# A change to a kernel

A Trainium2 kernel in raw Bass. Each change is traced through the code before it is run; then its result is given, and at the end why.

## The inputs

From the reference program:

~~~python
kernel_name = 'mk_adj_resnorm_d4_adj_r2_b6daa0'
~~~

The reference program's inputs, by name, type and shape:

~~~text
x: float32 [32, 256, 384]
adj: bool [32, 256, 256]
L0_gnn_W: float32 [12, 384, 32]
L0_gnn_b: float32 [32]
L0_gnn_w_src: float32 [12, 32, 1]
L0_gnn_w_dst: float32 [12, 32, 1]
L0_gnn_H_w: float32 [384, 384]
L0_gnn_H_b: float32 [384]
L1_gnn_Wq: float32 [384, 384]
L1_gnn_bq: float32 [384]
L1_gnn_Wk: float32 [384, 384]
L1_gnn_bk: float32 [384]
L1_gnn_Wv: float32 [384, 384]
L1_gnn_bv: float32 [384]
L1_gnn_Wf: float32 [384, 384]
L1_gnn_bf: float32 [384]
L2_gnn_Wq: float32 [384, 384]
L2_gnn_bq: float32 [384]
L2_gnn_Wk: float32 [384, 384]
L2_gnn_bk: float32 [384]
L2_gnn_Wv: float32 [384, 384]
L2_gnn_bv: float32 [384]
L2_gnn_Wf: float32 [384, 384]
L2_gnn_bf: float32 [384]
L3_gnn_Wq: float32 [384, 384]
L3_gnn_bq: float32 [384]
L3_gnn_Wk: float32 [384, 384]
L3_gnn_bk: float32 [384]
L3_gnn_Wv: float32 [384, 384]
L3_gnn_bv: float32 [384]
L3_gnn_Wf: float32 [384, 384]
L3_gnn_bf: float32 [384]
~~~

## The kernel

This version passes the check below. Parts that the changes do not touch are left out, as marked.

~~~python
import concourse.bass as bass
from concourse import mybir
from contextlib import ExitStack
F32 = mybir.dt.float32
F32R = mybir.dt.float32r
BF16 = mybir.dt.bfloat16
U8 = mybir.dt.uint8
ALU = mybir.AluOpType
ACT = mybir.ActivationFunctionType
P = 128
B, N, D = 32, 256, 384
NT = N // P
DC = D // P
HALVES = B // 2
EPS = 1e-5
GAT_HEADS, GAT_DIM = 12, 32
HEADS, HEAD_DIM = 6, 64
LAYERS = 3
NEG = -9000000000000000.0
MASKED_GAT = -1e30
BIG = 3e38
START = 4
def at(per_unit, half, u, n):
    return half * (2 * per_unit) + (u * per_unit + n + START)
def start(eng, *sems):
    for s in sems:
        eng.sem_inc(s, START)
def f32(ap):
    return ap.bitcast(F32)
def every_slot(eng, first, slot):
    last = first + (HALVES - 1)
# ... lines 32 to 34 left out
        half = first + pair
# ... lines 36 to 39 left out
def behind(cur, prev, heads, j, lag):
    unit, h = (cur, j - lag) if j >= lag else (prev, j - lag + heads)
    return (*unit, h) if unit else None
def held(eng, sem, value, passed):
    eng.wait_ge(sem, value)
    eng.sem_inc(passed, 1)
def product(pe, out, a, b, first=True, last=True):
    pe.matmul(out, a[1], b[0], start=first, stop=False)
    pe.matmul(out, a[0], b[1], start=False, stop=False)
    return pe.matmul(out, a[0], b[0], start=False, stop=last)
def gat_phase(nc, x, adj, y, w, w_sd, b_row, hb_rows, ident_dram, sel_dram, fold_dram):
    STEPS = 9
    GROUPS = GAT_HEADS // 2
    with ExitStack() as ctx:
        def sb(name, shape, dt=F32):
            return ctx.enter_context(nc.sbuf_tensor("g_" + name, shape, dt))
        def sem(name):
            return ctx.enter_context(nc.semaphore("g_" + name))
# ... lines 58 to 69 left out
        sel = sb("sel", [P, 2, GAT_HEADS])
        fold = sb("fold", [P, 2 * GAT_DIM])
        sel_dst = sb("sel_dst", [P, GAT_HEADS, P], F32R)
        sel_src = sb("sel_src", [P, GAT_HEADS, N], F32R)
        half_neg = sb("half_neg", [P, NT])
        xt_hi, xt_lo = sb("xt_hi", [P, DC, N], F32R), sb("xt_lo", [P, DC, N], F32R)
        th = sb("th", [P, NT, D])
        tt_hi, tt_lo = sb("tt_hi", [P, DC, N], F32R), sb("tt_lo", [P, DC, N], F32R)
        sd = [sb(f"sd{p}", [P, N], F32R) for p in range(2)]
        h_split = [sb(f"h_split{p}", [P, NT, GAT_HEADS, P], F32R) for p in range(2)]
        gate = [sb(f"gate{p}", [P, NT, D]) for p in range(2)]
        v_sb = sb("v", [P, 3, NT, N])
        exps = sb("exps", [P, 4, NT, N])
# ... lines 83 to 85 left out
        pt_hi, pt_lo = sb("pt_hi", [P, 3, NT, N], F32R), sb("pt_lo", [P, 3, NT, N], F32R)
        ct = [sb(f"ct{p}", [P, GROUPS, N]) for p in range(2)]
        cx = sb("cx", [P, NT, D])
        ce = sb("ce", [P, NT, D])
# ... lines 90 to 92 left out
        mv = sb("mv", [P, NT, 2])
        var = sb("var", [P, NT])
        rstd = sb("rstd", [P, NT])
        out_sb = [sb(f"out{p}", [P, NT, D]) for p in range(2)]
        z_ps = [ctx.enter_context(nc.psum_tensor(f"g_z{i}", [P, NT, N], F32)) for i in range(2)]
        pt_ps = [ctx.enter_context(nc.psum_tensor(f"g_pt{i}", [P, NT, N], F32)) for i in range(2)]
        cx_ps = [ctx.enter_context(nc.psum_tensor(f"g_cx{i}", [P, 512], F32)) for i in range(2)]
        pj_ps = [ctx.enter_context(nc.psum_tensor(f"g_pj{i}", [P, 512], F32)) for i in range(2)]
        passed = sem("passed")
        x_loaded = [sem(f"x_loaded{p}") for p in range(2)]
        stored = [sem(f"stored{p}") for p in range(2)]
        consts_loaded = sem("consts_loaded")
        consts_ready, zeros_ready, half_ready = sem("consts_ready"), sem("zeros_ready"), sem("half_ready")
        w_hi_done, w_split, hb_ready = sem("w_hi_done"), sem("w_split"), sem("hb_ready")
        mask_ready, x_share, x_used = sem("mask_ready"), sem("x_share"), sem("x_used")
        pj_made = sem("pj_made")
        pj_hi = sem("pj_hi")
        hi_copied = sem("hi_copied")
        pj_read = sem("pj_read")
        back_made, back_read = sem("back_made"), sem("back_read")
        scores, lrelu, maxed = sem("scores"), sem("lrelu"), sem("maxed")
        exped, inverted = sem("exped"), sem("inverted")
        transposed, pt_hi_done, pt_split = sem("transposed"), sem("pt_hi_done"), sem("pt_split")
        contexts, ctx_read, ctx_bias, ctx_min, ctx_exp, elu_done = (
            sem("contexts"), sem("ctx_read"), sem("ctx_bias"), sem("ctx_min"), sem("ctx_exp"), sem("elu_done"))
        gate_done = sem("gate_done")
        gated, summed, bn, aggr = sem("gated"), sem("summed"), sem("bn"), sem("aggr")
        var_eps, rstd_done, ln_done = sem("var_eps"), sem("rstd_done"), sem("ln_done")
        X, H, TT, G, SD, LAST = 0, 2, 4, 6, 7, 8
        ALL = tuple(range(DC))
        PE_PLAN = {0: [(X, ALL)], 1: [], 2: [(X + 1, ALL)], 3: [(H, (0, 1))], 4: [(H, (2,))], 5: [(H + 1, (0, 1))], 6: [(H + 1, (2,))],
                   7: [(TT, ALL)], 8: [(TT + 1, ALL), (G, (0,))], 9: [(G, (1, 2))], 10: [(SD, ALL)], 11: [(LAST, ALL)]}
        PLAN = {j: k for j, made in PE_PLAN.items() for k, chunks in made if DC - 1 in chunks}
        BACK_PLAN = {4: 0, 5: 1}
        BANK = {X: 0, X + 1: 1, H: 2, H + 1: 4, TT: 6, TT + 1: 7, G: 8, SD: 9, LAST: 10}
        HI_STEPS = {H: 1, H + 1: 2, SD: 3}
        READ_STEPS = {X: 1, X + 1: 2, H: 3, H + 1: 4, TT: 5, TT + 1: 6, SD: 7}
        COPY_STEPS = {X: 1, X + 1: 2, TT: 3, TT + 1: 4}
        T_LAG, C_LAG = 2, 4
        def step(half, u, k):
            return at(STEPS, half, u, k)
        def reads(half, u, k):
            return at(len(READ_STEPS), half, u, READ_STEPS[k])
        def pj_bank(u, k):
            return pj_ps[(u + 1 + BANK[k]) % 2]
        def back_bank(u):
            return pj_ps[u % 2]
        block = ctx.enter_context(nc.Block())
        @block.sync
        def _(sp):
            def load(half, u):
                s = half * 2 + u
                sp.dma_start(x_sb[u][:, :, :], x[bass.ds(s, 1), :, :].rearrange("o (t p) d -> p (o t) d", p=P)).then_inc(x_loaded[u], 16)
                sp.dma_start(adj_sb[u][:, :, :], adj[bass.ds(s, 1), :, :].rearrange("o (t p) d -> p (o t) d", p=P)).then_inc(x_loaded[u], 16)
            def store(half, u):
                held(sp, ln_done, at(NT, half, u, NT), passed)
                sp.dma_start(y[bass.ds(half * 2 + u, 1), :, :].rearrange("o (t p) d -> p (o t) d", p=P), out_sb[u][:, :, :]).then_inc(stored[u], 16)
            start(sp, *stored)
            load(0, 0)
            for tile, source in ((ident, ident_dram), (sel, sel_dram), (fold, fold_dram), (w_stage, w), (sd_stage, w_sd), (hb_stage, hb_rows)):
                sp.dma_start(tile[:], source).then_inc(consts_loaded, 16)
            sp.dma_start(b_sb[:, :], b_row.partition_broadcast(P)).then_inc(consts_loaded, 16)
            load(0, 1)
            def load_again(half, u):
                held(sp, x_used, at(1, half, u, 1), passed)
                load(half + 1, u)
            load_again(0, 0)
            load_again(0, 1)
            store(0, 0)
            with sp.Fori(0, HALVES - 2) as i:
                load_again(i + 1, 0)
                store(i, 1)
                load_again(i + 1, 1)
                store(i + 1, 0)
            store(HALVES - 2, 1)
            store(HALVES - 1, 0)
            store(HALVES - 1, 1)
            for u in range(2):
                sp.wait_ge(stored[u], 16 * HALVES + START)
        @block.gpsimd
        def _(pool):
            start(pool, mask_ready, x_share, x_used, ctx_bias, summed, rstd_done, var_eps, ln_done)
            pool.memset(half_neg[:, :], -0.5).then_inc(half_ready, 1)
            for p in range(2):
                pool.memset(f32(h_split[p][:, :, :, :]), 0.0).then_inc(zeros_ready, 1)
            def make_mask(half, u, prev):
                if prev:
                    pool.wait_ge(scores, at(GAT_HEADS, *prev, GAT_HEADS))
                held(pool, x_loaded[u], half * 32 + 32, passed)
                pool.tensor_scalar(mask[u][:, :, :], adj_sb[u][:, :, :], -1.0, -MASKED_GAT, ALU.add, ALU.mult).then_inc(mask_ready, 1)
            def inverse_std(half, u, eps):
                held(pool, aggr, at(NT, half, u, NT), passed)
                pool.tensor_scalar(var[:, :], mv[:, :, 1], eps, None, ALU.add).then_inc(var_eps, 1)
                pool.wait_ge(var_eps, at(1, half, u, 1))
                pool.tensor_tensor(rstd[:, :], var[:, :], half_neg[:, :], ALU.pow).then_inc(rstd_done, 1)
            def add_bias(half, u):
                for t in range(NT):
                    pool.wait_ge(back_read, at(NT, half, u, t + 1))
                    last = pool.tensor_tensor(cx[:, t, :], cx[:, t, :], b_sb[:, :], ALU.add)
                last.then_inc(ctx_bias, 1)
            def total(half, u):
                held(pool, gated, at(1, half, u, 1), passed)
                pool.tensor_tensor(mix[:, :, :], mix[:, :, :], residual[u][:, :, :], ALU.add).then_inc(summed, 1)
            def share_of_x(half, u):
                pool.wait_ge(summed, at(1, half, u, -1))
                held(pool, gate_done, at(NT, half, u, NT), passed)
                pool.tensor_scalar(residual[u][:, :, :], gate[u][:, :, :], -1.0, 3.0, ALU.mult, ALU.add).then_inc(x_share, 1)
                pool.wait_ge(x_share, at(1, half, u, 1))
                pool.tensor_tensor(residual[u][:, :, :], residual[u][:, :, :], x_sb[u][:, :, :], ALU.mult).then_inc(x_used, 1)
            def layer_norm(half, u):
                pool.wait_ge(stored[u], half * 16 + START)
                held(pool, rstd_done, at(1, half, u, 1), passed)
                for t in range(NT):
                    pool.tensor_scalar(out_sb[u][:, t, :], mix[:, t, :], mv[:, t, 0:1], rstd[:, t:t + 1], ALU.subtract, ALU.mult).then_inc(ln_done, 1)
            def slot(cur, nxt, prev):
                for j in range(GAT_HEADS):
                    if nxt and j == 2:
                        make_mask(*nxt, prev)
                    if cur and j == 4:
                        share_of_x(*cur)
                    if prev and j == 6:
                        add_bias(*prev)
                    if prev and j == 9:
                        total(*prev)
                    if prev and j == 11:
                        inverse_std(*prev, 4 * EPS)
                        layer_norm(*prev)
            pool.wait_ge(half_ready, 1)
            every_slot(pool, 0, slot)
        def parts(u, t):
            g = h_split[u][:, t, :, :].rearrange("p (c b) n -> p c (b n)", b=2)
            firsts = (0, P + 2 * GAT_DIM)
            return [(g[:, :, f:f + GAT_DIM], g[:, :, f + GAT_DIM:f + 2 * GAT_DIM]) for f in firsts]
        @block.scalar
        def _(act):
            start(act, pj_hi, lrelu, exped, pt_hi_done, ctx_read, ctx_exp, gate_done)
            act.wait_ge(consts_loaded, 7 * 16)
            for m in range(2):
                act.activation(w_hi[:, m], w_stage[:, m], ACT.Identity).then_inc(w_hi_done, 1)
            act.activation(sd_hi[:, :, :], sd_stage[:, :, :], ACT.Identity).then_inc(w_hi_done, 1)
            act.activation(hb_hi[:, :], hb_stage[:, :], ACT.Identity).then_inc(w_hi_done, 1)
            act.wait_ge(w_hi_done, 4)
            act.activation(hb[0:32, :], hb_hi[0:32, :], ACT.Identity)
            act.activation(ones[:, :], hb_stage[:, 0:P], ACT.Identity, scale=0.0, bias=1.0).then_inc(hb_ready, 1)
            act.wait_ge(zeros_ready, 2)
            def hi_of_step(half, u, k, prev):
                ps = pj_bank(u, k)
                act.wait_ge(pj_made, step(half, u, k) + 1)
                if k == SD:
                    act.activation(sd[u][:, :], ps[:, 0:N], ACT.Identity).then_inc(pj_hi, 1)
                    return
                t = k - H
                act.activation(th[:, t, :], ps[:, 0:D], ACT.Tanh)
                src = ps[:, 0:D].rearrange("p (c b e) -> p c b e", b=2, e=GAT_DIM)
                if prev:
                    act.wait_ge(contexts, at(GAT_HEADS, *prev, GAT_HEADS))
                for b, (hi, _) in enumerate(parts(u, t)):
                    last = act.activation(hi, src[:, :, b, :], ACT.Identity)
                last.then_inc(pj_hi, 1)
            def gate_tanh(half, u, k):
                t = 0 if k == G else 1
                act.wait_ge(x_used, at(1, half, u, -1))
                act.wait_ge(gated, at(1, half, u, -1))
                act.wait_ge(pj_made, step(half, u, k) + 1)
                act.activation(gate[u][:, t, :], pj_bank(u, k)[:, 0:D], ACT.Tanh, scale=0.5).then_inc(gate_done, 1)
            def slot(cur, nxt, prev):
                for j in range(GAT_HEADS):
                    if cur:
                        act.wait_ge(scores, at(GAT_HEADS, *cur, j + 1))
                        act.wait_ge(exped, at(GAT_HEADS, *cur, j - 2))
                        act.activation(v_sb[:, j % 3], z_ps[j % 2][:, :, :], ACT.Relu, scale=-0.8).then_inc(lrelu, 1)
                    if head := behind(cur, prev, GAT_HEADS, j, 1):
                        half, u, h = head
                        act.wait_ge(maxed, at(GAT_HEADS, half, u, h + 1))
                        act.wait_ge(transposed, at(GAT_HEADS, half, u, h - 3))
                        for t in range(NT):
                            last = act.activation(exps[:, h % 4, t, :], v_sb[:, h % 3, t, :], ACT.Exp, scale=-1.0,
                                                  bias=nmax[:, u, h, t:t + 1], accum_out=sums[:, u, h, t:t + 1])
                        last.then_inc(exped, 1)
                    if nxt and PLAN.get(j) in HI_STEPS:
                        hi_of_step(*nxt, PLAN[j], prev)
                    if head := behind(cur, prev, GAT_HEADS, j, T_LAG):
                        half, u, h = head
                        act.wait_ge(transposed, at(GAT_HEADS, half, u, h + 1))
                        act.wait_ge(contexts, at(GAT_HEADS, half, u, h - 2))
                        act.activation(pt_hi[:, h % 3], pt_ps[h % 2][:, :, :], ACT.Identity).then_inc(pt_hi_done, 1)
                    head = behind(cur, prev, GAT_HEADS, j, C_LAG)
                    if head and head[2] % 2 == 1:
                        half, u, h = head
                        c = h // 2
                        act.wait_ge(contexts, at(GAT_HEADS, half, u, h + 1))
                        act.activation(ct[u][:, c, :], cx_ps[c % 2][:, 0:N], ACT.Identity).then_inc(ctx_read, 1)
                    if prev and j == 8:
                        act.wait_ge(ctx_min, at(1, *prev, 1))
                        act.activation(ce[:, :, :], ce[:, :, :], ACT.Exp).then_inc(ctx_exp, 1)
                    if nxt and PLAN.get(j) in (G, LAST):
                        gate_tanh(*nxt, PLAN[j])
            every_slot(act, 0, slot)
        @block.vector
        def _(dve):
            start(dve, pj_read, hi_copied, back_read, maxed, inverted, pt_split, ctx_min, elu_done, gated, bn, aggr)
            dve.wait_ge(consts_loaded, 7 * 16)
            dve.tensor_copy(ident_bf[:, :], ident[:, :])
            dve.tensor_copy(sel_dst[:, :, :], sel[:, 0, :].unsqueeze(2).to_broadcast([P, GAT_HEADS, P]))
            dve.tensor_copy(sel_src[:, :, :], sel[:, 1, :].unsqueeze(2).to_broadcast([P, GAT_HEADS, N])).then_inc(consts_ready, 1)
            for m in range(2):
                dve.wait_ge(w_hi_done, m + 1)
                dve.tensor_tensor(w_lo[:, m], w_stage[:, m], f32(w_hi[:, m]), ALU.subtract).then_inc(w_split, 1)
            dve.wait_ge(w_hi_done, 3)
            dve.tensor_tensor(sd_lo[:, :, :], sd_stage[:, :, :], f32(sd_hi[:, :, :]), ALU.subtract).then_inc(w_split, 1)
            dve.wait_ge(w_hi_done, 4)
            dve.tensor_tensor(hb[32:64, :], hb_stage[32:64, :], f32(hb_hi[32:64, :]), ALU.subtract).then_inc(w_split, 1)
            def lo_of_step(half, u, k):
                ps = pj_bank(u, k)
                if k in COPY_STEPS:
                    hi, lo, first = (xt_hi, xt_lo, X) if k < H else (tt_hi, tt_lo, TT)
                    cols = slice((k - first) * P, (k - first + 1) * P)
                    src = ps[:, 0:D].rearrange("p (c n) -> p c n", c=DC)
                    dve.wait_ge(pj_made, step(half, u, k) + 1)
                    dve.tensor_copy(hi[:, :, cols], src).then_inc(hi_copied, 1)
                    dve.wait_ge(hi_copied, at(len(COPY_STEPS), half, u, COPY_STEPS[k]))
                    dve.tensor_tensor(lo[:, :, cols], src, f32(hi[:, :, cols]), ALU.subtract).then_inc(pj_read, 1)
                    return
                dve.wait_ge(pj_hi, at(len(HI_STEPS), half, u, HI_STEPS[k]))
                if k in (H, H + 1):
                    src = ps[:, 0:D].rearrange("p (c b e) -> p c b e", b=2, e=GAT_DIM)
                    for b, (hi, lo) in enumerate(parts(u, k - H)):
                        last = dve.tensor_tensor(lo, src[:, :, b, :], f32(hi), ALU.subtract)
                    last.then_inc(pj_read, 1)
                elif k == SD:
                    for q in (1, 3):
                        rows = slice(32 * q, 32 * q + 32)
                        last = dve.tensor_tensor(sd[u][rows, :], ps[rows, 0:N], f32(sd[u][rows, :]), ALU.subtract)
                    last.then_inc(pj_read, 1)
            def invert(half, u):
                dve.wait_ge(exped, at(GAT_HEADS, half, u, GAT_HEADS))
                dve.reciprocal(recs[:, u, :, :], sums[:, u, :, :]).then_inc(inverted, 1)
            def divide(half, u, t):
                dve.wait_ge(inverted, at(1, half, u, 1))
                dve.wait_ge(back_made, at(NT, half, u, t + 1))
                dve.tensor_tensor(cx[:, t, :].rearrange("p (h e) -> p h e", e=GAT_DIM),
                                  back_bank(u)[:, 0:D].rearrange("p (h e) -> p h e", e=GAT_DIM),
                                  recs[:, u, :, t].unsqueeze(2).to_broadcast([P, GAT_HEADS, GAT_DIM]), ALU.mult).then_inc(back_read, 1)
            def elu_argument(half, u):
                dve.wait_ge(ctx_bias, at(1, half, u, 1))
                dve.tensor_scalar(ce[:, :, :], cx[:, :, :], 0.0, None, ALU.min).then_inc(ctx_min, 1)
            def elu_and_gate(half, u):
                dve.wait_ge(ctx_exp, at(1, half, u, 1))
                dve.scalar_tensor_tensor(cx[:, :, :], ce[:, :, :], -1.0, cx[:, :, :], ALU.add, ALU.max).then_inc(elu_done, 1)
                dve.wait_ge(elu_done, at(1, half, u, 1))
                dve.wait_ge(ln_done, at(NT, half, u, 0))
                dve.scalar_tensor_tensor(mix[:, :, :], gate[u][:, :, :], 1.0, cx[:, :, :], ALU.add, ALU.mult).then_inc(gated, 1)
            def statistics(half, u):
                dve.wait_ge(summed, at(1, half, u, 1))
                for t in range(NT):
                    dve.bn_stats(stats[:, t, :], mix[:, t, :]).then_inc(bn, 1)
                for t in range(NT):
                    held(dve, bn, at(NT, half, u, t + 1), passed)
                    dve.bn_aggr(mv[:, t, :], stats[:, t, :]).then_inc(aggr, 1)
            def slot(cur, nxt, prev):
                for j in range(GAT_HEADS):
                    if cur:
                        held(dve, lrelu, at(GAT_HEADS, *cur, j + 1), passed)
                        for t in range(NT):
                            last = dve.tensor_tensor_reduce(
                                out=v_sb[:, j % 3, t, :], in0=z_ps[j % 2][:, t, :], in1=v_sb[:, j % 3, t, :], scale=-1.0,
                                scalar=BIG, op0=ALU.add, op1=ALU.min, accum_out=nmax[:, cur[1], j, t:t + 1])
                        last.then_inc(maxed, 1)
                    if prev and j - 1 in BACK_PLAN:
                        divide(*prev, BACK_PLAN[j - 1])
                    if prev and j == 9:
                        elu_and_gate(*prev)
                    if nxt and PLAN.get(j) in READ_STEPS:
                        lo_of_step(*nxt, PLAN[j])
                    if head := behind(cur, prev, GAT_HEADS, j, T_LAG):
                        half, u, h = head
                        dve.wait_ge(pt_hi_done, at(GAT_HEADS, half, u, h + 1))
                        dve.tensor_tensor(pt_lo[:, h % 3], pt_ps[h % 2][:, :, :], f32(pt_hi[:, h % 3]), ALU.subtract).then_inc(pt_split, 1)
                    if prev and j == 2:
                        invert(*prev)
                    if prev and j == 7:
                        elu_argument(*prev)
                    if prev and j == 11:
                        statistics(*prev)
            every_slot(dve, 0, slot)
        @block.tensor
        def _(pe):
            start(pe, pj_made, back_made, scores, transposed, contexts)
            def make_step(half, u, k, chunks):
                ps = pj_bank(u, k)
                if chunks[0] == 0:
                    if k == X:
                        pe.wait_ge(pj_read, reads(half, u, SD) - len(READ_STEPS))
                    elif k == TT + 1:
                        pe.wait_ge(back_read, at(NT, half, u, -NT))
                    elif k in (X + 1, LAST):
                        pe.wait_ge(gate_done, at(NT, half, u, 0 if k == X + 1 else 1))
                    else:
                        pe.wait_ge(pj_read, reads(half, u, {H: X + 1, H + 1: H, TT: H + 1, G: TT, SD: TT + 1}[k]))
                if k in (X, X + 1):
                    t = k - X
                    pe.wait_ge(x_loaded[u], half * 32 + 32)
                    for c in chunks:
                        last = pe.transpose(ps[:, c * P:(c + 1) * P], x_sb[u][:, t, c * P:(c + 1) * P], ident[:, :])
                elif k in (H, H + 1, G, LAST):
                    m = 0 if k in (H, H + 1) else 1
                    t = 0 if k in (H, G) else 1
                    rows = slice(t * P, (t + 1) * P)
                    for c in chunks:
                        last = product(pe, ps[:, 0:D], (xt_hi[:, c, rows], xt_lo[:, c, rows]), (w_hi[:, m, c, :], w_lo[:, m, c, :]),
                                       first=c == 0, last=m == 0 and c == DC - 1)
                    if m == 1 and DC - 1 in chunks:
                        last = pe.matmul(ps[:, 0:D], ones[:, :], hb[:, :], start=False, stop=True)
                elif k in (TT, TT + 1):
                    t = k - TT
                    for c in chunks:
                        last = pe.transpose(ps[:, c * P:(c + 1) * P], th[:, t, c * P:(c + 1) * P], ident[:, :])
                else:
                    for c in chunks:
                        last = product(pe, ps[:, 0:N], (sd_hi[:, c, :], sd_lo[:, c, :]), (tt_hi[:, c, :], tt_lo[:, c, :]),
                                       first=c == 0, last=c == DC - 1)
                if DC - 1 in chunks:
                    last.then_inc(pj_made, 1)
            def make_back(half, u, t, cur, nxt):
                if t == 0:
                    pe.wait_ge(ctx_read, at(GROUPS, half, u, GROUPS))
                    if nxt:
                        pe.wait_ge(pj_read, reads(*nxt, X + 1))
                    else:
                        pe.wait_ge(gate_done, at(NT, *(cur or (half, u)), NT))
                else:
                    pe.wait_ge(back_read, at(NT, half, u, t))
                for c in range(GROUPS):
                    last = pe.matmul(back_bank(u)[:, c * 2 * GAT_DIM:(c + 1) * 2 * GAT_DIM], ct[u][:, c, t * P:(t + 1) * P], fold[:, :], start=True, stop=True)
                last.then_inc(back_made, 1)
            def slot(cur, nxt, prev):
                for j in range(GAT_HEADS):
                    if cur:
                        half, u = cur
                        if j == 0:
                            pe.wait_ge(pj_read, reads(half, u, SD))
                            pe.wait_ge(mask_ready, at(1, half, u, 1))
                        pe.wait_ge(maxed, at(GAT_HEADS, half, u, j - 1))
                        for t in range(NT):
                            z = z_ps[j % 2][:, t, :]
                            pe.matmul(z, sel_dst[:, j, :], sd[u][:, :], start=True, stop=False)
                            pe.matmul(z, sd[u][:, t * P:(t + 1) * P], sel_src[:, j, :], start=False, stop=False)
                            last = pe.matmul(z, ident_bf[:, :], mask[u][:, t, :], start=False, stop=True)
                        last.then_inc(scores, 1)
                    for k, chunks in PE_PLAN[j] if nxt else ():
                        make_step(*nxt, k, chunks)
                    if head := behind(cur, prev, GAT_HEADS, j, T_LAG):
                        half, u, h = head
                        pe.wait_ge(exped, at(GAT_HEADS, half, u, h + 1))
                        pe.wait_ge(pt_split, at(GAT_HEADS, half, u, h - 1))
                        for t in range(NT):
                            for kt in range(NT):
                                last = pe.transpose(pt_ps[h % 2][:, kt, t * P:(t + 1) * P], exps[:, h % 4, t, kt * P:(kt + 1) * P], ident[:, :])
                        last.then_inc(transposed, 1)
                    if head := behind(cur, prev, GAT_HEADS, j, C_LAG):
                        half, u, h = head
                        c = h // 2
                        pe.wait_ge(pt_split, at(GAT_HEADS, half, u, h + 1))
                        if h % 2 == 0:
                            pe.wait_ge(ctx_read, at(GROUPS, half, u, c - 1))
                        for kt in range(NT):
                            for part in (pt_lo, pt_hi):
                                last = pe.matmul(cx_ps[c % 2][:, 0:N], h_split[u][:, kt, h, :], part[:, h % 3, kt, :],
                                                 start=h % 2 == 0 and kt == 0 and part is pt_lo,
                                                 stop=h % 2 == 1 and kt == NT - 1 and part is pt_hi)
                        last.then_inc(contexts, 1)
                    if prev and j in BACK_PLAN:
                        make_back(*prev, BACK_PLAN[j], cur, nxt)
# ... lines 466 to 470 left out
def attention_phase(nc, y, adj, w, b_col, b_row, ident_dram):
    STEPS = 7
    Q, K, V, O = range(4)
    with ExitStack() as ctx:
        def sb(name, shape, dt=F32):
            return ctx.enter_context(nc.sbuf_tensor("a_" + name, shape, dt))
        def sem(name):
            return ctx.enter_context(nc.semaphore("a_" + name))
# ... lines 479 to 507 left out
        s_ps = [ctx.enter_context(nc.psum_tensor(f"a_s{i}", [P, NT, N], F32)) for i in range(2)]
        pt_ps = [ctx.enter_context(nc.psum_tensor(f"a_pt{i}", [P, NT, N], F32)) for i in range(2)]
        cx_ps = [ctx.enter_context(nc.psum_tensor(f"a_cx{i}", [P, 512], F32)) for i in range(2)]
        pj_ps = [ctx.enter_context(nc.psum_tensor(f"a_pj{i}", [P, 512], F32)) for i in range(2)]
# ... lines 512 to 518 left out
        pj_made = sem("pj_made")
        pj_hi = sem("pj_hi")
        pj_read = sem("pj_read")
        back_made, back_read = sem("back_made"), sem("back_read")
        v_hi_done, v_split = sem("v_hi_done"), sem("v_split")
        scores, maxed, exped = sem("scores"), sem("maxed"), sem("exped")
        inverted, normed = sem("inverted"), sem("normed")
        transposed, pt_hi_done, pt_split = sem("transposed"), sem("pt_hi_done"), sem("pt_split")
        contexts, ct_hi_done, ct_split = sem("contexts"), sem("ct_hi_done"), sem("ct_split")
        bn, aggr, var_eps, rstd_done, ln_done = sem("bn"), sem("aggr"), sem("var_eps"), sem("rstd_done"), sem("ln_done")
        X, C, VS = 0, 2, 5
        HI_STEPS = VS
        BACK_AT = VS
        PLAN = {0: X, 2: C + 1, 3: C + 2, 5: VS + 1}
        LATE_PLAN = {0: X + 1, 1: C, 4: VS}
        BACK_PLAN, LATE_BACK_PLAN = {4: 1}, {3: 0}
        T_LAG, C_LAG = 2, 3
        W_DMAS = 3 * 16
        def step(half, u, k):
            return at(STEPS, half, u, k)
        def pj_bank(u, k):
            return pj_ps[(u + 1 + k) % 2]
        def back_bank(u, t):
            return pj_ps[(u + 1 + BACK_AT + t) % 2]
        def head_rows(h):
            return slice((h % 2) * HEAD_DIM, (h % 2 + 1) * HEAD_DIM)
        def samples(half, u):
            return y[bass.ds(half * 2 + u, 1), :, :].rearrange("o (t p) d -> p (o t) d", p=P)
        block = ctx.enter_context(nc.Block())
        def layers(eng, begin, slot):
# ... lines 549 to 552 left out
        def _(sp):
            def load(pair, u):
                sp.dma_start(x_sb[u][:, :, :], samples(pair, u)).then_inc(x_loaded[u], 16)
                sp.dma_start(adj_sb[u][:, :, :], adj[bass.ds(pair * 2 + u, 1), :, :].rearrange("o (t p) d -> p (o t) d", p=P)).then_inc(x_loaded[u], 16)
            def load_weights(layer):
                sp.dma_start(w_stage[:, :, :, :], w[bass.ds(layer, 1), :, :].rearrange("o p n -> p (o n)").rearrange("p (m c n) -> p m c n", m=4, c=DC)).then_inc(w_loaded, 16)
                sp.dma_start(bc_stage[:, :, :], b_col[bass.ds(layer, 1), :, :].rearrange("o p n -> p (o n)").rearrange("p (m c) -> p m c", m=2)).then_inc(w_loaded, 16)
                sp.dma_start(br_stage[:, :, :], b_row[bass.ds(layer, 1), :].rearrange("o n -> (o n)").rearrange("(m n) -> m n", m=2).partition_broadcast(P)).then_inc(w_loaded, 16)
            def store(half, pair, u):
                held(sp, ln_done, at(NT, half, u, NT), passed)
                sp.dma_start(samples(pair, u), out_sb[u][:, :, :]).then_inc(stored[u], 16)
            def load_again(half, u, pair):
                held(sp, x_biased, at(1, half, u, 1), passed)
                load(pair, u)
            def layer_samples(layer, more):
                first = layer * HALVES
                for u in range(2):
                    load_again(first, u, 1)
                with sp.Fori(0, HALVES - 2) as pair:
                    for u in range(2):
                        load_again(first + pair + 1, u, pair + 2)
                        store(first + pair, pair, u)
                for u in range(2):
                    if more:
                        load_again(first + (HALVES - 1), u, 0)
                    store(first + (HALVES - 2), HALVES - 2, u)
                for u in range(2):
                    store(first + (HALVES - 1), HALVES - 1, u)
            start(sp, *stored)
            sp.dma_start(ident[:, :], ident_dram).then_inc(ident_loaded, 16)
            load(0, 0)
            load_weights(0)
            load(0, 1)
            with sp.Fori(0, LAYERS - 1) as layer:
                held(sp, w_split, layer * 4 + 4, passed)
                held(sp, b_ready, layer + 1, passed)
                load_weights(layer + 1)
                layer_samples(layer, True)
            layer_samples(LAYERS - 1, False)
            for u in range(2):
                sp.wait_ge(stored[u], 16 * HALVES * LAYERS + START)
# ... lines 594 to 630 left out
            def slot(cur, nxt, prev):
                for j in range(HEADS):
                    if nxt and j == 0:
                        make_mask(*nxt)
                    if nxt and j == 5:
                        add_output_bias(*nxt)
                        for t in range(NT):
                            low_v(*nxt, t)
                    if prev and j == 4:
                        inverse_std(*prev, EPS)
                        layer_norm(*prev)
            layers(pool, begin, slot)
        @block.scalar
        def _(act):
            start(act, pj_hi, v_hi_done, exped, pt_hi_done, ct_hi_done)
            def hi_of_step(half, u, k):
                ps = pj_bank(u, k)
                if k >= VS:
                    t = k - VS
                    act.wait_ge(pj_read, step(half, u, k) + 1)
                    src = v[:, t, :].rearrange("p (h two d) -> p h two d", two=2, d=HEAD_DIM)
                    for s in range(2):
                        last = act.activation(v_hi[u][:, t, s::2, s * HEAD_DIM:(s + 1) * HEAD_DIM], src[:, :, s, :], ACT.Identity)
                    last.then_inc(v_hi_done, 1)
                    return
                act.wait_ge(pj_made, step(half, u, k) + 1)
                if k < C:
                    cols = slice((k - X) * P, (k - X + 1) * P)
                    act.activation(xt_hi[:, :, cols], ps[:, 0:D].rearrange("p (c n) -> p c n", c=DC), ACT.Identity).then_inc(pj_hi, 1)
                else:
                    c = k - C
                    for m in (Q, K):
                        last = act.activation(qk_hi[u][:, c, m, :], ps[:, m * N:(m + 1) * N], ACT.Identity, bias=bc[:, m, c:c + 1])
                    last.then_inc(pj_hi, 1)
            def begin(layer):
                act.wait_ge(w_loaded, layer * W_DMAS + W_DMAS)
# ... lines 667 to 671 left out
            def slot(cur, nxt, prev):
                for j in range(HEADS):
                    if nxt and j - 1 in LATE_PLAN:
                        hi_of_step(*nxt, LATE_PLAN[j - 1])
                    if head := behind(cur, prev, HEADS, j, 1):
                        half, u, h = head
                        i = (HEADS * u + h) % 4
                        act.wait_ge(maxed, at(HEADS, half, u, h + 1))
                        act.wait_ge(transposed, at(HEADS, half, u, h - 3))
                        for t in range(NT):
                            last = act.activation(probs[:, i, t, :], logits[:, h % 2, t, :], ACT.Exp, scale=-1.0,
                                                  bias=nmax[:, u, h, t:t + 1], accum_out=sums[:, u, h, t:t + 1])
                        last.then_inc(exped, 1)
                    if nxt and j in PLAN and PLAN[j] < VS:
                        hi_of_step(*nxt, PLAN[j])
                    if head := behind(cur, prev, HEADS, j, T_LAG):
                        half, u, h = head
                        act.wait_ge(transposed, at(HEADS, half, u, h + 1))
                        act.wait_ge(contexts, at(HEADS, half, u, h - 1))
                        act.activation(pt_hi[:, h % 2], pt_ps[h % 2][:, :, :], ACT.Identity).then_inc(pt_hi_done, 1)
                    head = behind(cur, prev, HEADS, j, C_LAG)
                    if head and head[2] % 2 == 1:
                        half, u, h = head
                        c = h // 2
                        act.wait_ge(contexts, at(HEADS, half, u, h + 1))
                        act.wait_ge(back_made, at(NT, half, u, 0))
                        act.activation(ct_hi[:, c, :], cx_ps[(3 * u + c) % 2][:, 0:N], ACT.Identity).then_inc(ct_hi_done, 1)
                    if nxt and j in PLAN and PLAN[j] >= VS:
                        hi_of_step(*nxt, PLAN[j])
            layers(act, begin, slot)
        @block.vector
        def _(dve):
            start(dve, pj_read, back_read, maxed, inverted, normed, pt_split, ct_split, bn, aggr)
            def lo_of_step(half, u, k):
                ps = pj_bank(u, k)
                if k >= VS:
                    t = k - VS
                    dve.wait_ge(pj_made, step(half, u, k) + 1)
                    dve.wait_ge(v_split, at(NT, half, u, 0))
                    dve.tensor_tensor(v[:, t, :], ps[:, 0:D], br[:, 0, :], ALU.add).then_inc(pj_read, 1)
                    return
                dve.wait_ge(pj_hi, at(HI_STEPS, half, u, k + 1))
                if k < C:
                    cols = slice((k - X) * P, (k - X + 1) * P)
                    dve.tensor_tensor(xt_lo[:, :, cols], ps[:, 0:D].rearrange("p (c n) -> p c n", c=DC), f32(xt_hi[:, :, cols]), ALU.subtract).then_inc(pj_read, 1)
                else:
                    c = k - C
                    for m in (Q, K):
                        last = dve.scalar_tensor_tensor(qk_lo[u][:, c, m, :], ps[:, m * N:(m + 1) * N], bc[:, m, c:c + 1],
                                                        f32(qk_hi[u][:, c, m, :]), ALU.add, ALU.subtract)
                    last.then_inc(pj_read, 1)
            def normalise(half, u, h):
                dve.wait_ge(exped, at(HEADS, half, u, h + 1))
                dve.reciprocal(recs[:, u, h, :], sums[:, u, h, :]).then_inc(inverted, 1)
                dve.wait_ge(inverted, at(HEADS, half, u, h + 1))
# ... lines 727 to 729 left out
            def begin(layer):
                dve.wait_ge(w_loaded, layer * W_DMAS + W_DMAS)
                dve.wait_ge(x_biased, layer * B + START)
                dve.wait_ge(pj_hi, layer * (HI_STEPS * B) + START)
                dve.tensor_copy(bc[:, :, :], bc_stage[:, :, :])
                dve.tensor_copy(br[:, :, :], br_stage[:, :, :]).then_inc(b_ready, 1)
# ... lines 736 to 739 left out
            def add_back(half, u, t):
                dve.wait_ge(x_biased, at(1, half, u, 1))
                dve.wait_ge(ln_done, at(NT, half, u, 0))
                dve.wait_ge(back_made, at(NT, half, u, t + 1))
                dve.tensor_tensor(mix[:, t, :], back_bank(u, t)[:, 0:D], residual[u][:, t, :], ALU.add).then_inc(back_read, 1)
            def statistics(half, u):
                for t in range(NT):
# ... lines 747 to 751 left out
            def slot(cur, nxt, prev):
                for j in range(HEADS):
                    if cur:
                        half, u = cur
                        if j == 0:
                            dve.wait_ge(mask_ready, at(1, half, u, 1))
                        dve.wait_ge(scores, at(HEADS, half, u, j + 1))
                        held(dve, exped, at(HEADS, half, u, j - 1), passed)
                        for t in range(NT):
                            last = dve.tensor_tensor_reduce(
                                out=logits[:, j % 2, t, :], in0=s_ps[j % 2][:, t, :], in1=mask[u][:, t, :], scale=-HEAD_DIM ** -0.5,
                                scalar=BIG, op0=ALU.add, op1=ALU.min, accum_out=nmax[:, u, j, t:t + 1])
                        last.then_inc(maxed, 1)
                    if nxt and j - 1 in LATE_PLAN:
                        lo_of_step(*nxt, LATE_PLAN[j - 1])
                    if prev and j - 1 in LATE_BACK_PLAN:
                        add_back(*prev, LATE_BACK_PLAN[j - 1])
                    if head := behind(cur, prev, HEADS, j, 1):
                        normalise(*head)
                    if nxt and j in PLAN:
                        lo_of_step(*nxt, PLAN[j])
                    if prev and j in BACK_PLAN:
                        add_back(*prev, BACK_PLAN[j])
                    if head := behind(cur, prev, HEADS, j, T_LAG):
                        half, u, h = head
                        dve.wait_ge(pt_hi_done, at(HEADS, half, u, h + 1))
                        dve.tensor_tensor(pt_lo[:, h % 2], pt_ps[h % 2][:, :, :], f32(pt_hi[:, h % 2]), ALU.subtract).then_inc(pt_split, 1)
                    head = behind(cur, prev, HEADS, j, C_LAG)
                    if head and head[2] % 2 == 1:
                        half, u, h = head
                        c = h // 2
                        dve.wait_ge(ct_hi_done, at(DC, half, u, c + 1))
                        dve.tensor_tensor(ct_lo[:, c, :], cx_ps[(3 * u + c) % 2][:, 0:N], f32(ct_hi[:, c, :]), ALU.subtract).then_inc(ct_split, 1)
                    if prev and j == 4:
                        statistics(*prev)
            layers(dve, begin, slot)
        @block.tensor
        def _(pe):
            def make_step(half, u, k):
                ps = pj_bank(u, k)
                n = step(half, u, k)
                pe.wait_ge(pj_read, n if k == C else n - 1)
                if k in (BACK_AT, BACK_AT + 1):
                    pe.wait_ge(back_read, at(NT, half, u, k - BACK_AT - 3))
                if k < C:
                    t = k - X
                    pe.wait_ge(x_loaded[u], half * 32 + 32)
                    for c in range(DC):
                        last = pe.transpose(ps[:, c * P:(c + 1) * P], x_sb[u][:, t, c * P:(c + 1) * P], ident[:, :])
                elif k < VS:
                    cols = slice((k - C) * P, (k - C + 1) * P)
                    for m in (Q, K):
                        for c in range(DC):
                            last = product(pe, ps[:, m * N:(m + 1) * N], (w_hi[:, m, c, cols], w_lo[:, m, c, cols]), (xt_hi[:, c, :], xt_lo[:, c, :]),
                                           first=c == 0, last=c == DC - 1)
                else:
                    rows = slice((k - VS) * P, (k - VS + 1) * P)
                    for c in range(DC):
                        last = product(pe, ps[:, 0:D], (xt_hi[:, c, rows], xt_lo[:, c, rows]), (w_hi[:, V, c, :], w_lo[:, V, c, :]),
                                       first=c == 0, last=c == DC - 1)
                last.then_inc(pj_made, 1)
            def make_back(half, u, t, nxt):
                if t == 0:
                    pe.wait_ge(ct_split, at(DC, half, u, DC))
                if nxt:
                    pe.wait_ge(pj_read, step(*nxt, BACK_AT - 1 + t))
                else:
                    pe.wait_ge(pj_read, step(half, u, STEPS))
                    pe.wait_ge(back_read, at(NT, half, u, 0))
                rows = slice(t * P, (t + 1) * P)
                for c in range(DC):
                    last = product(pe, back_bank(u, t)[:, 0:D], (ct_hi[:, c, rows], ct_lo[:, c, rows]), (w_hi[:, O, c, :], w_lo[:, O, c, :]),
                                   first=c == 0, last=c == DC - 1)
                last.then_inc(back_made, 1)
# ... lines 826 to 828 left out
            def slot(cur, nxt, prev):
                for j in range(HEADS):
                    if cur:
                        half, u = cur
                        if j == 0:
                            pe.wait_ge(pj_read, step(half, u, VS))
                        pe.wait_ge(maxed, at(HEADS, half, u, j - 1))
                        c, rows = j // 2, head_rows(j)
                        for t in range(NT):
                            nodes = slice(t * P, (t + 1) * P)
                            last = product(pe, s_ps[j % 2][:, t, :], (qk_hi[u][rows, c, Q, nodes], qk_lo[u][rows, c, Q, nodes]),
                                           (qk_hi[u][rows, c, K, :], qk_lo[u][rows, c, K, :]))
                        last.then_inc(scores, 1)
                    if nxt and j in PLAN:
                        make_step(*nxt, PLAN[j])
                    if prev and j in BACK_PLAN:
                        make_back(*prev, BACK_PLAN[j], nxt)
                    if head := behind(cur, prev, HEADS, j, T_LAG):
                        half, u, h = head
                        i = (HEADS * u + h) % 4
                        pe.wait_ge(normed, at(HEADS, half, u, h + 1))
                        pe.wait_ge(pt_split, at(HEADS, half, u, h - 1))
                        for t in range(NT):
                            for kt in range(NT):
                                last = pe.transpose(pt_ps[h % 2][:, kt, t * P:(t + 1) * P], probs[:, i, t, kt * P:(kt + 1) * P], ident[:, :])
                        last.then_inc(transposed, 1)
                    if head := behind(cur, prev, HEADS, j, C_LAG):
                        half, u, h = head
                        c = h // 2
                        pe.wait_ge(pt_split, at(HEADS, half, u, h + 1))
                        if h == 0:
                            pe.wait_ge(v_split, at(NT, half, u, NT))
                        if h % 2 == 0:
                            pe.wait_ge(ct_split, at(DC, half, u, c - 1))
                        for kt in range(NT):
                            last = product(pe, cx_ps[(3 * u + c) % 2][:, 0:N], (v_hi[u][:, kt, h, :], v_lo[u][:, kt, h, :]),
                                           (pt_hi[:, h % 2, kt, :], pt_lo[:, h % 2, kt, :]),
                                           first=h % 2 == 0 and kt == 0, last=h % 2 == 1 and kt == NT - 1)
                        last.then_inc(contexts, 1)
                    if nxt and j in LATE_PLAN:
                        make_step(*nxt, LATE_PLAN[j])
                    if prev and j in LATE_BACK_PLAN:
                        make_back(*prev, LATE_BACK_PLAN[j], nxt)
            start(pe, pj_made, back_made, scores, transposed, contexts)
            pe.wait_ge(ident_loaded, 16)
            layers(pe, begin, slot)
def build(nc, x, adj, gat_w, gat_sd, gat_b, gat_hb, att_w, att_b_col, att_b_row, ident, sel, fold, y):
    gat_phase(nc, x, adj, y, gat_w, gat_sd, gat_b, gat_hb, ident, sel, fold)
    attention_phase(nc, y, adj, att_w, att_b_col, att_b_row, ident)
def kernel(**inputs):
# ... lines 879 to 882 left out
    def rows_in(mats):
        return np.ascontiguousarray(np.stack([m.reshape(DC, P, -1) for m in mats]).transpose(2, 0, 1, 3))
    w_heads = a["L0_gnn_W"].transpose(1, 0, 2).reshape(D, D)
    w_sd = np.zeros((D, P), np.float32)
    for h in range(GAT_HEADS):
        rows = slice(h * GAT_DIM, (h + 1) * GAT_DIM)
        for q, name in enumerate(("L0_gnn_w_dst", "L0_gnn_w_dst", "L0_gnn_w_src", "L0_gnn_w_src")):
            w_sd[rows, 32 * q + h] = a[name][h, :, 0]
# ... lines 891 to 895 left out
    arrays = {
# ... lines 897 to 900 left out
        "gat_b": np.tile(a["L0_gnn_b"], GAT_HEADS),
        "gat_hb": np.concatenate([np.tile(np.concatenate([a["L0_gnn_H_b"][None], np.zeros((31, D), np.float32)]), (2, 1))]),
# ... lines 903 to 907 left out
        "fold": np.kron(np.eye(2), np.tile(np.eye(GAT_DIM), (2, 1))).astype(np.float32),
# ... lines 909 to 911 left out
    drams = [nc.dram_tensor(n, v.shape, mybir.dt.from_np(v.dtype), kind="ExternalInput").ap() for n, v in arrays.items()]
    y = nc.dram_tensor("y", (B, N, D), F32, kind="ExternalOutput").ap()
# ... lines 914 to 916 left out
~~~

## The check

Each version is built for the chip and then run in the instruction-level simulator with its race detector on. The run must end, and the outputs must be finite and agree with the reference within bounds. A version can fail by a data race, a semaphore race, a deadlock, NaN or inf, wrong values, a read of memory that it has not written, or a refusal by the build. The simulator fills memory that was never written with NaN and refuses most reads of bytes that still belong to an earlier tile. The race detector takes semaphore waits and drains, with what follows from them, as order. Queue order serves between TensorE's matmuls and transposes, except in the row-tile case below; on another engine it does not order a compute instruction's write after an earlier compute instruction's read, whatever the distance. It also counts as data races, when nothing orders them, two engines on one PSUM bank and 32-partition quadrant, reads included; two matmuls from different row tiles of one tiling mode into one bank and quadrant; and two Pool instructions in which different Q7 cores both read or both write the same 16 partitions, the cores being counted from each operand's start partition. A wait on an engine's compute instruction covers its earlier compute instructions. Most reads of SBUF or PSUM bytes last written under another tensor's name are refused, padding included.

## Change 1, to the kernel above

~~~diff
--- before.py
+++ after.py
@@ -108,6 +108,7 @@
         pj_made = sem("pj_made")
         pj_hi = sem("pj_hi")
         hi_copied = sem("hi_copied")
+        tanh_done = sem("tanh_done")
         pj_read = sem("pj_read")
         back_made, back_read = sem("back_made"), sem("back_read")
         scores, lrelu, maxed = sem("scores"), sem("lrelu"), sem("maxed")
@@ -124,7 +125,7 @@
                    7: [(TT, ALL)], 8: [(TT + 1, ALL), (G, (0,))], 9: [(G, (1, 2))], 10: [(SD, ALL)], 11: [(LAST, ALL)]}
         PLAN = {j: k for j, made in PE_PLAN.items() for k, chunks in made if DC - 1 in chunks}
         BACK_PLAN = {4: 0, 5: 1}
-        BANK = {X: 0, X + 1: 1, H: 2, H + 1: 4, TT: 6, TT + 1: 7, G: 8, SD: 9, LAST: 10}
+        BANK = {X: 0, X + 1: 1, H: 0, H + 1: 0, TT: 1, TT + 1: 0, G: 1, SD: 0, LAST: 1}
         HI_STEPS = {H: 1, H + 1: 2, SD: 3}
         READ_STEPS = {X: 1, X + 1: 2, H: 3, H + 1: 4, TT: 5, TT + 1: 6, SD: 7}
         COPY_STEPS = {X: 1, X + 1: 2, TT: 3, TT + 1: 4}
@@ -133,10 +134,9 @@
             return at(STEPS, half, u, k)
         def reads(half, u, k):
             return at(len(READ_STEPS), half, u, READ_STEPS[k])
-        def pj_bank(u, k):
-            return pj_ps[(u + 1 + BANK[k]) % 2]
-        def back_bank(u):
-            return pj_ps[u % 2]
+        def pj_bank(k):
+            return pj_ps[BANK[k]]
+        back_bank = pj_ps[1]
         block = ctx.enter_context(nc.Block())
         @block.sync
         def _(sp):
@@ -225,7 +225,7 @@
             return [(g[:, :, f:f + GAT_DIM], g[:, :, f + GAT_DIM:f + 2 * GAT_DIM]) for f in firsts]
         @block.scalar
         def _(act):
-            start(act, pj_hi, lrelu, exped, pt_hi_done, ctx_read, ctx_exp, gate_done)
+            start(act, pj_hi, tanh_done, lrelu, exped, pt_hi_done, ctx_read, ctx_exp, gate_done)
             act.wait_ge(consts_loaded, 7 * 16)
             for m in range(2):
                 act.activation(w_hi[:, m], w_stage[:, m], ACT.Identity).then_inc(w_hi_done, 1)
@@ -236,25 +236,25 @@
             act.activation(ones[:, :], hb_stage[:, 0:P], ACT.Identity, scale=0.0, bias=1.0).then_inc(hb_ready, 1)
             act.wait_ge(zeros_ready, 2)
             def hi_of_step(half, u, k, prev):
-                ps = pj_bank(u, k)
+                ps = pj_bank(k)
                 act.wait_ge(pj_made, step(half, u, k) + 1)
                 if k == SD:
                     act.activation(sd[u][:, :], ps[:, 0:N], ACT.Identity).then_inc(pj_hi, 1)
                     return
                 t = k - H
-                act.activation(th[:, t, :], ps[:, 0:D], ACT.Tanh)
                 src = ps[:, 0:D].rearrange("p (c b e) -> p c b e", b=2, e=GAT_DIM)
                 if prev:
                     act.wait_ge(contexts, at(GAT_HEADS, *prev, GAT_HEADS))
                 for b, (hi, _) in enumerate(parts(u, t)):
                     last = act.activation(hi, src[:, :, b, :], ACT.Identity)
                 last.then_inc(pj_hi, 1)
+                act.activation(th[:, t, :], ps[:, 0:D], ACT.Tanh).then_inc(tanh_done, 1)
             def gate_tanh(half, u, k):
                 t = 0 if k == G else 1
                 act.wait_ge(x_used, at(1, half, u, -1))
                 act.wait_ge(gated, at(1, half, u, -1))
                 act.wait_ge(pj_made, step(half, u, k) + 1)
-                act.activation(gate[u][:, t, :], pj_bank(u, k)[:, 0:D], ACT.Tanh, scale=0.5).then_inc(gate_done, 1)
+                act.activation(gate[u][:, t, :], pj_bank(k)[:, 0:D], ACT.Tanh, scale=0.5).then_inc(gate_done, 1)
             def slot(cur, nxt, prev):
                 for j in range(GAT_HEADS):
                     if cur:
@@ -303,7 +303,7 @@
             dve.wait_ge(w_hi_done, 4)
             dve.tensor_tensor(hb[32:64, :], hb_stage[32:64, :], f32(hb_hi[32:64, :]), ALU.subtract).then_inc(w_split, 1)
             def lo_of_step(half, u, k):
-                ps = pj_bank(u, k)
+                ps = pj_bank(k)
                 if k in COPY_STEPS:
                     hi, lo, first = (xt_hi, xt_lo, X) if k < H else (tt_hi, tt_lo, TT)
                     cols = slice((k - first) * P, (k - first + 1) * P)
@@ -331,7 +331,7 @@
                 dve.wait_ge(inverted, at(1, half, u, 1))
                 dve.wait_ge(back_made, at(NT, half, u, t + 1))
                 dve.tensor_tensor(cx[:, t, :].rearrange("p (h e) -> p h e", e=GAT_DIM),
-                                  back_bank(u)[:, 0:D].rearrange("p (h e) -> p h e", e=GAT_DIM),
+                                  back_bank[:, 0:D].rearrange("p (h e) -> p h e", e=GAT_DIM),
                                   recs[:, u, :, t].unsqueeze(2).to_broadcast([P, GAT_HEADS, GAT_DIM]), ALU.mult).then_inc(back_read, 1)
             def elu_argument(half, u):
                 dve.wait_ge(ctx_bias, at(1, half, u, 1))
@@ -379,16 +379,19 @@
         def _(pe):
             start(pe, pj_made, back_made, scores, transposed, contexts)
             def make_step(half, u, k, chunks):
-                ps = pj_bank(u, k)
+                ps = pj_bank(k)
                 if chunks[0] == 0:
                     if k == X:
                         pe.wait_ge(pj_read, reads(half, u, SD) - len(READ_STEPS))
-                    elif k == TT + 1:
+                    elif k == TT:
                         pe.wait_ge(back_read, at(NT, half, u, -NT))
+                        pe.wait_ge(tanh_done, at(NT, half, u, NT))
                     elif k in (X + 1, LAST):
                         pe.wait_ge(gate_done, at(NT, half, u, 0 if k == X + 1 else 1))
                     else:
-                        pe.wait_ge(pj_read, reads(half, u, {H: X + 1, H + 1: H, TT: H + 1, G: TT, SD: TT + 1}[k]))
+                        if k == H + 1:
+                            pe.wait_ge(tanh_done, at(NT, half, u, 1))
+                        pe.wait_ge(pj_read, reads(half, u, {H: X, H + 1: H, TT + 1: H + 1, G: TT, SD: TT + 1}[k]))
                 if k in (X, X + 1):
                     t = k - X
                     pe.wait_ge(x_loaded[u], half * 32 + 32)
@@ -423,7 +426,7 @@
                 else:
                     pe.wait_ge(back_read, at(NT, half, u, t))
                 for c in range(GROUPS):
-                    last = pe.matmul(back_bank(u)[:, c * 2 * GAT_DIM:(c + 1) * 2 * GAT_DIM], ct[u][:, c, t * P:(t + 1) * P], fold[:, :], start=True, stop=True)
+                    last = pe.matmul(back_bank[:, c * 2 * GAT_DIM:(c + 1) * 2 * GAT_DIM], ct[u][:, c, t * P:(t + 1) * P], fold[:, :], start=True, stop=True)
                 last.then_inc(back_made, 1)
             def slot(cur, nxt, prev):
                 for j in range(GAT_HEADS):
~~~

### Trace

1. Hunks in order.
- New semaphore `tanh_done`.
- `BANK` becomes fixed indices: bank 0 holds X, H, H+1, TT+1, SD; bank 1 holds X+1, TT, G, LAST.
- `pj_bank(k)` loses `u`; `back_bank` is always `pj_ps[1]`.
- ScalarE seeds `tanh_done` with START = 4.
- `hi_of_step`: the Tanh into `th` moves behind the instruction that carries `pj_hi`, and increments `tanh_done`.
- `gate_tanh`, `lo_of_step`, `divide`, `make_back`: new bank names.
- `make_step`: TT waits on `back_read` and `tanh_done`; H+1 waits on `tanh_done`; H now waits on `reads(X)`, TT+1 on `reads(H+1)`.

2. `every_slot` is partly left out. The calls are taken as `slot(cur, nxt, prev)` on consecutive samples, the first sample as `nxt` being (0, 0), which has no `prev`.

3. Old banks against new. The old `BANK` values have parity X 0, X+1 1, H 0, H+1 0, TT 0, TT+1 1, G 0, SD 1, LAST 0, added to u+1 of `nxt`. The old back bank was `prev`'s u, which equals `nxt`'s u, so it had parity 1 in the same frame. The parity alternated per sample, so X of the next sample landed on SD's bank. New: X is bank 0 and SD is bank 0, and X waits `reads(half,u,SD) - 7`, the previous sample's SD read. X+1 is bank 1 with LAST, and waits `gate_done` at n=0, the previous sample's second gate. Both reuses are guarded by the wait on the right reader.

4. Counts of `tanh_done`. One increment at H (j=4) and one at H+1 (j=6), two per sample, and `at(NT, ...)` has per_unit 2. Sample (0,0): waits 5 for H+1 and 6 for TT. Sample (0,1): 7 and 8. Sample (15,1): `at(2,15,1,2)` = 60+2+2+4 = 68 = 4 + 32·2. The counts agree. One engine increments it, in its own order.

5. The moved Tanh. `pj_bank(H)` = `pj_ps[0]`, shape [128, 512] fp32, 2 KiB per partition, one bank. ScalarE at j=4, sample (0,0):
- `act.wait_ge(pj_made, step(half, u, k) + 1)`, value 0+2+4+1 = 7.
- two Identity activations from `src`, a view of `ps[:, 0:D]`; `last.then_inc(pj_hi, 1)` takes `pj_hi` from 4 to 5.
- `act.activation(th[:, t, :], ps[:, 0:D], ACT.Tanh).then_inc(tanh_done, 1)`, reading columns 0 to 383 on all 128 partitions.

VectorE at j=4, `lo_of_step` with k = H:
- `dve.wait_ge(pj_hi, at(len(HI_STEPS), half, u, HI_STEPS[k]))`, value 5.
- `dve.tensor_tensor(lo, src[:, :, b, :], f32(hi), ALU.subtract)` twice, reading the same `ps[:, 0:D]`.

6. Does anything order the Tanh against those two subtracts? In the old code the Tanh came before the instruction carrying `pj_hi`, and a wait on an engine's compute instruction covers its earlier compute instructions, so VectorE entered the bank after all three ScalarE reads. Now `pj_hi` covers only the two Identity copies. The Tanh is a later instruction.

The other VectorE waits before the subtracts at j=4:
- `held(dve, lrelu, at(GAT_HEADS, *cur, j + 1), passed)`: the Relu of j=4, which ScalarE issues before `hi_of_step` in that iteration, so it does not cover the Tanh.
- `divide` runs at j=5 and j=6 only.
- `pt_hi_done` is waited after `lo_of_step`; the one from j=3 precedes the Tanh on ScalarE.
- VectorE never waits on `tanh_done`; the only waits on it are in `make_step`, for H+1 and TT.

The reverse direction: ScalarE has no wait between `last.then_inc(pj_hi, 1)` and the Tanh, so the Tanh does not follow the subtracts.

Through TensorE: H+1 is made after `tanh_done`, but the subtracts of H do not wait for H+1.

So ScalarE and VectorE both read `pj_ps[0]`, all four quadrants, with no order between them. The check counts two engines on one PSUM bank and quadrant as a race, reads included. The Trainium skill, page "PSUM — Partial Sum Buffer", states the hardware side: a ScalarE read overlapping a VectorE read on one bank and quadrant raises a collision error and can return wrong data. This pair exists at j=4 of the first slot that has a `nxt`.

7. The same pair at j=6, k = H+1. VectorE first runs `divide(*prev, 1)`, waiting on `inverted` and `back_made`; that `back_made` comes from TensorE at j=5, which knows only the first Tanh. It then waits `pj_hi` = 6 for (0,0) and reads bank 0 while the second Tanh is unordered. The fault recurs twice per sample, to (15,1).

8. H now waits `pj_read` at `reads(X)` and no longer at `reads(X+1)`. Bank 0's last reader is X's `lo_of_step`, so the bank is free at 5 for (0,0). H multiplies `xt_hi[:, c, rows]` with rows 0:128, written by step X, so its operands are ready. H+1 uses rows 128:256, written by step X+1. It waits `reads(H)` = 7, above X+1's count of 6, and these increments all come from VectorE. The weaker wait is enough.

9. TT in bank 1 at j=7. Earlier users are X+1, read by VectorE, then `make_back` at j=4 and j=5, read by `divide`. TT waits `back_read` at `at(2,half,u,-2)`. For nxt = (1,0) that is 4−2+4 = 6, and prev = (0,0) has its second divide at `at(2,0,0,2)` = 6, a match. Without `prev` the value is 2 or 4 and passes at once; the X+1 read is then covered by H+1's earlier wait on `reads(H)`. TT reads `th[:, 0, :]` after `tanh_done` reaches the second Tanh, which also serves TT+1's read of `th[:, 1, :]`.

10. TT+1 in bank 0 follows H+1's readers: `reads(H+1)` covers VectorE, and TT's `tanh_done` wait covers ScalarE. G in bank 1 waits `reads(TT)`. SD in bank 0 waits `reads(TT+1)`, which also delivers `tt_hi` and `tt_lo`. LAST in bank 1 waits for G's gate, `gate_done` at n=1. Each successor waits on its predecessor's reader.

11. `make_back` in bank 1 at t=0 waits `reads(*nxt, X+1)`. Without `nxt` it waits `gate_done` at `cur`'s LAST, or without `cur` at its own sample's LAST, which sits in bank 1. At t=1 it waits for the first divide. Open groups: H spans j=3 to 4 and H+1 spans j=5 to 6 in bank 0, while the `start=True` matmuls of `make_back` hit bank 1. G spans j=8 to 9 in bank 1, with TT+1 in bank 0. No group loses its written-bits.

12. Deadlock? H+1 at TensorE j=5 waits for the Tanh of ScalarE j=4, which needs `pj_made` from TensorE j=4 and `contexts` of `prev`, finished at j=3. TT at j=7 waits for the Tanh of j=6, which needs TensorE j=6. No cycle forms. The rewrite of `th` by the next sample follows `pj_made` of its H, which covers the earlier TT transposes.

13. Weighing. The bank reassignment and the new TensorE waits close everywhere traced. The moved Tanh leaves ScalarE and VectorE unordered on `pj_ps[0]`, on every schedule, starting with sample (0,0) at step H. No earlier fault was found. The forecast is a data race, a PSUM bank conflict between two readers.

Verdict before the run: it fails with a data race (chance of passing: 3 in 100).

### Result

The version failed with a data race.

~~~text
PsumBankConflict: PSUM bank conflict (core 0): DVE READ(g_pj0) and the earlier Activation READ(g_pj0) both use PSUM bank 6, partitions 0-31, and nothing orders them: the earlier instruction is Activation instruction #9 and engine DVE is only synchronized with Activation instructions through #8.
Prior Instruction I-347 : ACT Activation out=[dt.float32@g_th_set:[[768, 128], [1, 384]]] in=[dt.float32@g_pj0_set:[[512, 128], [1, 384]], 0, 1, 0] func=ActivationFunctionType.Tanh  update:S[g_tanh_done]++1
Current Instruction I-1103 : DVE TensorTensor wait:S[g_pj_hi]>=5 out=[dt.float32r@g_h_split0_set+32:[[3072, 128], [256, 6], [1, 32]]] in=[dt.float32@g_pj0_set:[[512, 128], [64, 6], [1, 32]], dt.float32@g_h_split0_set:[[3072, 128], [256, 6], [1, 32]]] op=AluOpType.subtract 
~~~

## Trying a fix

Steps 5, 6 and 7 found this: Activation #9 is sample (0,0)'s H Tanh, which increments `g_tanh_done`; DVE's `g_pj_hi`>=5 covers only #8, the second Identity. ScalarE must wait for VectorE's `pj_read` before either Tanh. That keeps the early `pj_hi`; one line serves H and H+1.

~~~diff
--- before.py
+++ after.py
@@ -249,4 +249,5 @@
                     last = act.activation(hi, src[:, :, b, :], ACT.Identity)
                 last.then_inc(pj_hi, 1)
+                act.wait_ge(pj_read, reads(half, u, k))
                 act.activation(th[:, t, :], ps[:, 0:D], ACT.Tanh).then_inc(tanh_done, 1)
             def gate_tanh(half, u, k):
~~~

For (0,0) the waits are 7 and 8, the counts after VectorE's H and H+1 subtracts, so both subtracts precede each Tanh. The risk is a deadlock: VectorE needs only the current Relu, the earlier `pj_hi` and, at j=6, a `back_made` from TensorE j=5, which needs the first Tanh alone. No cycle appears. Later `pj_read` increments come from VectorE in order. A fault hidden in the bank moves remains possible but was not found. Chance of passing: 90 in 100.

The patched version passed the check.

The run confirms that no fault is left that the check sees; the patched version was not run on a chip. The patch cures the fault, giving up the Tanh's overlap with VectorE's subtracts. "must wait" is one way: a Tanh before `pj_hi` would do. "needs only" is false: VectorE also waits on `pt_hi_done`, `inverted` and an earlier `back_made`. "the first Tanh alone" is false: TensorE also waits on `back_read`, `exped` and `pt_split`.

## Why change 1 failed

The deciding rule is the check's: two engines on one PSUM bank and quadrant conflict when nothing orders them, reads included, and a wait on an engine's compute instruction covers it and its earlier compute instructions, not its later ones. Before the change the Tanh stood ahead of the instruction carrying `pj_hi`.

A chip would be harmed if the two reads overlap (not run): the Trainium skill, page "PSUM — Partial Sum Buffer", reports a collision error and mostly wrong data.

The trace in hindsight. Steps 5 and 6 decided it, and the run bears them out. Step 2 took the calling order of the partly left-out `every_slot` as an assumption; the value 5 fits (0,0) as the first `nxt`. The repeat at H+1 in step 7 is not shown by the run; the patched version orders both steps with the one added wait, so neither was tested alone. It keeps the new `BANK`, `tanh_done` and the TensorE waits of steps 3, 8, 9, 10 and 11. Its pass supports these together, in the simulator only.

To carry over. When an instruction that reads a PSUM bank is moved behind the one carrying a semaphore increment, list every engine that touches the bank behind a wait on that semaphore, directly or through other engines, readers included. Each such access by another engine to the same quadrant must be ordered with the moved instruction, before it or after it. A new semaphore for the moved instruction puts behind it only the work that follows a wait on it; an access that must come first needs a wait ahead of the moved instruction, as in the patch.
